# A change to a kernel

A Trainium2 kernel in raw Bass. Each change is traced through the code before it is run; then its result is given, and at the end why.

## The inputs

The reference program's inputs, by name, type and shape:

~~~text
x: float32 [8192, 128]
adj: int32 [8192, 8192]
L1_gnn_W: float32 [128, 128]
L1_gnn_a: float32 [256, 1]
L2_gnn_W: float32 [128, 128]
L2_gnn_a: float32 [256, 1]
L3_gnn_W: float32 [128, 128]
L3_gnn_a: float32 [256]
~~~

## The kernel

This version passes the check below. Parts that the changes do not touch are left out, as marked.

~~~python
from contextlib import ExitStack
import concourse.bass as bass
from concourse import mybir
F32 = mybir.dt.float32
BF16 = mybir.dt.bfloat16
FP8 = mybir.dt.float8e4
I32 = mybir.dt.int32
U32 = mybir.dt.uint32
U8 = mybir.dt.uint8
U16 = mybir.dt.uint16
ALU = mybir.AluOpType
ACT = mybir.ActivationFunctionType
AXX = mybir.AxisListType.X
# ... lines 14 to 16 left out
T = N // P
WORD = 16
WPG = P // WORD
COLS = 2 * WPG
# ... lines 21 to 36 left out
TC = CI // P
# ... lines 38 to 57 left out
S = N // W
# ... lines 59 to 73 left out
def hold(eng, sem, value):
    eng.wait_ge(sem, value)
    if not isinstance(value, int):
        eng.sem_inc(SPARE[0], 1)
# ... lines 78 to 93 left out
    def __init__(self, eng, sem, base=0):
        self.eng, self.sem, self.base, self.n = eng, sem, base, 0
    def did(self, ins):
        self.n += 1
        ins.then_inc(self.sem, 1)
    def settle(self):
        if self.base + self.n > 0:
            self.eng.wait_ge(self.sem, self.base + self.n)
    def do(self, ins):
        self.did(ins)
        self.settle()
class Count:
    def __init__(self, eng, sem, start=0):
        self.eng, self.sem, self.at, self.n = eng, sem, start, 0
    def wait(self, n=1):
# ... lines 109 to 111 left out
    def did(self, ins):
        self.n += 1
        ins.then_inc(self.sem, 1)
    def settle(self):
        n, self.n = self.n, 0
        self.wait(n)
    def do(self, ins):
        self.did(ins)
        self.settle()
class Tally:
    def __init__(self, eng, sem, start=0):
        self.eng, self.sem, self.n = eng, sem, 0
        self.reg = eng.alloc_register(f"tally_{sem.name}")
        eng.reg_mov(self.reg, start)
    def wait(self, n=1):
        self.eng.reg_add(self.reg, self.reg, n)
        hold(self.eng, self.sem, self.reg)
    def did(self, ins):
        self.n += 1
        ins.then_inc(self.sem, 1)
    def settle(self):
        n, self.n = self.n, 0
        self.wait(n)
    def do(self, ins):
        self.did(ins)
        self.settle()
def neighbour_max(nc, x, adj, mask_t, x_ext, nm, deg, consts, constants):
    ident_b, ident, powers, code_no, firsts, row_no, sel, found, due, stats = consts
    nohas = found
    with ExitStack() as ctx:
        sb = lambda n, s, d: ctx.enter_context(nc.sbuf_tensor(n, s, d))
        sem = SEMS[0]
        adjb = sb("adjb", [P, PIECES, PW], I32)
        stage = sb("stage", [P, 2, T, CI], FP8)
        lone = sb("lone", [P, 2, 2, CI], FP8)
        top = sb("top", [P, 2, CI], F32)
        merged = sb("merged", [P, CI], F32)
        ring = sb("ring", [P, SLOTS, F], F32)
        xs = sb("xs", [P, 3, T, F], BF16)
        codes = sb("codes", [P, NW], F32)
        opens = sb("opens", [P, T, WPG], F32)
        top_bit = sb("top_bit", [P, 1], F32)
        keys = sb("keys", [P, NW + (DEEP - 1) * MORE], F32)
        many = sb("many", [P, MORE], F32)
        many_no = sb("many_no", [P, MORE], I32)
        many_high = sb("many_high", [P, DEEP - 1, MORE], F32)
        srt = sb("srt", [P, SRT], F32)
        base = sb("base", [P, SRT], I32)
        four = sb("four", [P, 1], I32)
        exponents = sb("exponents", [P, 1], I32)
        pad = sb("pad", [P, SRT], F32)
        junk = stats[:, :, 0]
        idx = sb("idx", [P, 2, SRT], U32)
        need = sb("need", [P, 2, 4], BF16)
        need_i = sb("need_i", [1, 2, 4], I32)
        missed = sb("missed", [P, 1], F32)
        missed_all = sb("missed_all", [P, 1], F32)
        flag = sb("flag", [P, 1], I32)
        ones = sb("ones", [P, 1], BF16)
        tp = [ctx.enter_context(nc.psum_tensor(f"tp{i}", [P, TRB, P], BF16)) for i in range(2)]
        tally = ctx.enter_context(nc.psum_tensor("tally", [P, T, COLS], F32))
        first_ps = ctx.enter_context(nc.psum_tensor("first_ps", [P, 2, CI], F32))
        sums = ctx.enter_context(nc.psum_tensor("sums", [P, 2, CI], F32))
        cnt, code_ps, before = tally[:, :, COLS - 1], tally[:, :, 0:WPG], tally[:, :, WPG:COLS - 1]
        spare_sums = tally[:, :, :].rearrange("p t c -> p (t c)")[:, 0:2 * CI].rearrange("p (a n) -> p a n", a=2)
        sums_of = lambda n, lasts: spare_sums if lasts and n > TC * 2 and n % 2 else sums[:, :, :]
        turned_ps = tp[1][:, :, :].rearrange("p a b -> p (a b)").bitcast(F32)
        need_ps = tp[1][0:1, 0, 0:8].bitcast(F32)
        high = keys[:, 0:NW]
        low_half = adjb[:, :, :].bitcast(BF16).rearrange("p h (n two) -> p h n two", two=2)[:, :, :, 0]
        constants_on_pool, constants_on_vector, again = constants(merged)
        x_in = [sem(f"x_in{k}") for k in range(XQ)]
        sel_made = sem("sel_made")
        x_copied = sem("x_copied")
        x_back = sem("x_back")
        rows_step = sem("rows_step")
        x_added = sem("x_added")
        split = sem("split")
        low_ready = sem("low_ready")
        low_in = sem("low_in")
        adj_in = [sem(f"adj_in{h}") for h in range(PIECES)]
        transposed = sem("transposed")
        evacuated = sem("evacuated")
        stage_out = [sem("stage_out0"), sem("stage_out1")]
        counted = sem("counted")
# ... lines 197 to 202 stand in the diff
        need_summed = sem("need_summed")
        need_in = sem("need_in")
        sums_ready = sem("sums_ready")
        sums_used = sem("sums_used")
        top_turned = sem("top_turned")
        top_merged = sem("top_merged")
        top_used = sem("top_used")
        dve_step = sem("dve_step")
        side_step = sem("side_step")
        ring_step = sem("ring_step")
        idx_ready = sem("idx_ready")
        upper_free = sem("upper_free")
        lower_free = sem("lower_free")
        rest_free = sem("rest_free")
        gathered = sem("gathered")
        blanked = sem("blanked")
        rest_ready = sem("rest_ready")
        missed_ready = sem("missed_ready")
        missed_shared = sem("missed_shared")
        flag_ready = sem("flag_ready")
        fb_adj = sem("fb_adj")
        fb_adj_used = sem("fb_adj_used")
        fb_x = sem("fb_x")
        fb_step = sem("fb_step")
        nm_done = sem("nm_done")
        block = ctx.enter_context(nc.Block())
        lim = xs[:, :, :, :].rearrange("p k t f -> p (k t f)").bitcast(F32)[:, 0:N]
        FJ = 32
        xb = stage[:, 0, :, :].rearrange("p a b -> p (a b)").bitcast(F32)[:, 0:FJ * F]
        fb_rows = stage[:, 1, :, :].rearrange("p a b -> p (a b)").bitcast(I32)
        tmp = stage[:, 0, :, :].rearrange("p a b -> p (a b)").bitcast(F32)[:, FJ * F:2 * FJ * F]
        x_again = adjb[:, :, :].rearrange("p h n -> p (h n)").bitcast(F32).rearrange("p (t f) -> p t f", f=F)
# ... lines 235 to 237 left out
        def _(sp):
            for h in range(PIECES):
                sp.dma_start(adjb[:, h, :], adj[0:P, h * PW:(h + 1) * PW]).then_inc(adj_in[h], 16)
            def rows(t):
                for h in range(PIECES):
                    hold(sp, transposed, (t - 1) * 8 + (h + 1) * HT)
                    sp.dma_start(adjb[:, h, :], adj[bass.ds(t * P, P), h * PW:(h + 1) * PW]).then_inc(adj_in[h], 16)
# ... lines 245 to 255 left out
            with sp.If(more != 0):
                with sp.Fori(0, T) as t:
                    hold(sp, fb_adj_used, t + 1)
                    sp.dma_start(fb_rows, adj[bass.ds(t * P, P), :]).then_inc(fb_adj, 16)
                    with sp.Fori(0, N // FJ) as s:
                        hold(sp, fb_step, (t * (N // FJ) + s) * 3 + 1)
                        sp.dma_start(
                            xb, x[bass.ds(s * FJ, FJ), :].rearrange("j f -> (j f)").partition_broadcast(P),
                        ).then_inc(fb_x, 16)
        @block.gpsimd
        def _(pool):
# ... lines 267 to 287 left out
            def gather(k, first, number, done):
                for s in range(first, first + number):
                    pool.indirect_dma_start(ring[:, s, :], None, x_ext,
                                            bass.IndirectOffsetOnAxis(ap=idx[:, k, s:s + 1], axis=0)).then_inc(done, 16)
# ... lines 292 to 309 left out
                hold(pool, rest_free, t + 1)
                gather(k, FIRST[1], SIZES[1], low_in)
                pool.reg_add(extra.reg, extra.reg, 16 * SIZES[1])
                hold(pool, need_in, t + 1)
                for g in range(SURE, GROUPS):
                    rows = pool.value_load(need_i[0:1, k, g - SURE:g - SURE + 1], min_val=0, max_val=P)
                    with pool.If(rows != 0):
                        gather(k, FIRST[g], SIZES[g], low_in)
                        pool.reg_add(extra.reg, extra.reg, 16 * SIZES[g])
                    with pool.If(rows == 0):
                        nc.gpsimd.memset(ring[:, FIRST[g]:FIRST[g] + SIZES[g], :], -BIG).then_inc(blanked, 1)
                        pool.reg_add(blanks.reg, blanks.reg, 1)
            with pool.Fori(0, T // 2 - 1) as it:
                tile(it * 2, 0)
                tile(it * 2 + 1, 1)
            tile(T - 2, 0, False)
            tile(T - 1, 1, False)
            report()
            pool.wait_ge(x_back, 16)
            for quad in range(NC - 1):
                at = slice(quad * TC, (quad + 1) * TC)
                pool.wait_ge(rows_step, quad + 1)
                nc.gpsimd.tensor_tensor(out=nm[:, at, :], in0=nm[:, at, :], in1=x_again[:, at, :], op=ALU.add).then_inc(x_added, 1)
            pool.wait_ge(missed_ready, 1)
            nc.gpsimd.partition_all_reduce(missed_all[:, :], missed[:, :], P, bass.bass_isa.ReduceOp.max).then_inc(missed_shared, 1)
        @block.scalar
        def _(act):
            act.sem_inc(evacuated, 2)
            act.wait_ge(opens_free, 1)
            def lone_pair(p, b):
                hold(act, first_made, p + 1)
                nc.scalar.activation(lone[:, b, :, :], first_ps[:, :, :], ACT.Relu, saturate=False).then_inc(lone_made, 1)
            def phase(t, q, k, turn=True, needs=True, pairs=None, quad=None):
# ... lines 343 to 349 stand in the diff
                                act.wait_ge(stage_out[q], quad * STORES * 16)
                        hold(act, transposed, t * 8 + e + 1)
                        nc.scalar.activation(stage[:, q, e * TRB:(e + 1) * TRB, k * P:(k + 1) * P],
                                             tp[e % 2][:, :, :].bitcast(U16), ACT.Sign, saturate=False).then_inc(evacuated, 1)
# ... lines 354 to 360 stand in the diff
            def store(quad, piece):
                if piece == 0:
                    act.wait_ge(evacuated, 2 + (quad + 1) * TC * 8)
                g = T // STORES
                rows = mask_t[quad, :, piece * g * CI:(piece + 1) * g * CI]
                act.dma_start(rows, stage[:, quad % 2, piece * g:(piece + 1) * g, :].rearrange("p a b -> p (a b)").bitcast(U8)).then_inc(stage_out[quad % 2], 16)
            for k in range(TC):
                phase(k, 0, k, needs=k >= 2, pairs=(-8, {8}) if k == TC - 1 else None, quad=0)
            for k in range(TC):
                phase(TC + k, 1, k, pairs=(8 * k, set(range(1, 9))), quad=0)
            for it in range(1, NC // 2):
                for q in range(2):
                    for k in range(TC):
                        phase((it * 2 + q) * TC + k, q, k, pairs=((it * 2 + q - 1) * 32 + 8 * k, set(range(1, 9))), quad=it)
            for k in range(TC):
                phase(T + k, 0, k, turn=False, needs=k < 2, pairs=((NC - 1) * 32 + 8 * k, set(range(1, 9 if k < TC - 1 else 8))))
            for q in range(2):
                act.wait_ge(stage_out[q], NC // 2 * STORES * 16)
            act.wait_ge(missed_shared, 1)
            nc.scalar.activation(flag[:, :], missed_all[:, :], ACT.Copy).then_inc(flag_ready, 1)
        @block.tensor
        def _(pe):
            pe.wait_ge(again, 5)
            def turn(t, e):
                if e % HT == 0:
                    hold(pe, adj_in[e // HT], (t + 1) * 16)
                pe.wait_ge(evacuated, t * 8 + e + 1)
                for i in range(TRB):
                    j = (e * TRB + i) * P
                    last = nc.tensor.transpose(tp[e % 2][:, i, :], low_half[:, j // PW, j % PW:j % PW + P], ident_b[:, :])
                last.then_inc(transposed, 1)
            def rows_in_need(s, k, turns):
                hold(pe, evacuated, (s + 2) * 8 + NEED_AT + 2 if turns else T * 8 + 2)
                hold(pe, need_made, s + 1)
                nc.tensor.matmul(need_ps, ones[:, :], need[:, k % 2, :], start=True, stop=True).then_inc(need_summed, 1)
            def count(q, k, e):
                for g in range(e * TRB, (e + 1) * TRB):
                    last = nc.tensor.matmul(tally[:, g, :], stage[:, q, g, k * P:(k + 1) * P], powers[:, :], start=True, stop=True)
                return last
            def firsts_of(p, q, n):
                hold(pe, lone_made, p)
                for a in range(2):
                    last = nc.tensor.matmul(first_ps[:, a, :], firsts[:, :], stage[:, q, 2 * n + a, :], start=True, stop=True)
                last.then_inc(first_made, 1)
            def sum_pair(p, b, n, lasts=False):
# ... lines 406 to 411 stand in the diff
                out = sums_of(n, lasts)
                for a in range(2):
                    for part_ in range(3):
                        last = nc.tensor.matmul(out[:, a, :], xs[:, part_, 2 * n + a, :], lone[:, b, a, :], start=(part_ == 0), stop=(part_ == 2))
                last.then_inc(sums_ready, 1)
            def turn_top(quad):
                hold(pe, top_merged, quad + 1)
                for k in range(TC):
                    last = nc.tensor.transpose(turned_ps[:, k * P:(k + 1) * P], merged[:, k * P:(k + 1) * P], ident[:, :])
# ... lines 421 to 431 stand in the diff
                            hold(pe, top_used, quad)
                        rows_in_need(t - 2, k, turns)
                    n = 8 * k + e
                    if quad is not None:
                        p = quad * 32 + n
                        if k == 0 and e == 0 and tops:
                            firsts_of(p + 1, 1 - q, n + 1)
                            sum_pair(p, n % 2, n)
                            hold(pe, evacuated, t * 8 + 2 if turns else T * 8 + 2)
                            turn_top(quad - 1)
                        else:
                            if n + 1 < 32:
                                firsts_of(p + 1, 1 - q, n + 1)
                            elif turns:
                                firsts_of(p + 1, q, 0)
                            sum_pair(p, n % 2, n, not turns)
                    elif k == TC - 1 and e == 7:
                        hold(pe, evacuated, t * 8 + 8 + 2)
# ... lines 450 to 458 stand in the diff
                        if e == 7:
                            last.then_inc(counted, 1)
            for k in range(TC):
                phase(k, 0, k, needs=k >= 2)
            for k in range(TC):
                phase(TC + k, 1, k, quad=0, tops=False)
            for it in range(1, NC // 2):
                for q in range(2):
                    for k in range(TC):
                        phase((it * 2 + q) * TC + k, q, k, quad=it * 2 + q - 1)
            for k in range(TC):
                phase(T + k, 0, k, turns=False, needs=k < 2, quad=NC - 1)
            turn_top(NC - 1)
        @block.vector
        def _(dve):
            constants_on_vector(dve)
            dve.sem_inc(sums_used, 1)
            dve.sem_inc(cnt_used, 1)
            steps = Steps(dve, dve_step)
            side = Steps(dve, side_step)
            tree = Steps(dve, ring_step)
            nc.vector.memset(top[:, 0, 0:F], -BIG).then_inc(low_ready, 1)
            steps.do(nc.vector.memset(ones[:, :], 1.0))
            steps.do(nc.vector.memset(opens[:, :, :], TOP_BIT))
            nc.vector.memset(top_bit[:, :], TOP_BIT).then_inc(opens_free, 1)
            steps.do(nc.vector.memset(need[:, :, :], 0.0))
            steps.do(nc.vector.memset(four[:, :], 4))
            steps.do(nc.vector.memset(exponents[:, :], EXPONENT))
            def split_quarter(i):
                at = slice(i * T // XQ, (i + 1) * T // XQ)
                dve.wait_ge(x_in[i], 16)
                for k in range(3):
                    nc.vector.tensor_copy(xs[:, k, at, :], nm[:, at, :]).then_inc(split, 1)
                    dve.wait_ge(split, 5 * i + 2 * k + 1)
                    if k < 2:
                        nc.vector.tensor_tensor(out=nm[:, at, :], in0=nm[:, at, :], in1=xs[:, k, at, :], op=ALU.subtract).then_inc(split, 1)
# ... lines 495 to 508 left out
            def into(s, first, second):
                tree.settle()
                one = lambda i: nm[:, bass.ds(s, 1), :] if i is None else ring[:, i:i + 1, :]
                return nc.vector.tensor_tensor(out=nm[:, bass.ds(s, 1), :], in0=one(first), in1=one(second), op=ALU.max)
            def merge(quad):
                hold(dve, sums_used, (quad + 1) * (T // 2) + 1)
                nc.vector.tensor_tensor(out=merged[:, :], in0=top[:, 0, :], in1=top[:, 1, :], op=ALU.max).then_inc(top_merged, 1)
            def take_top(quad):
                hold(dve, top_turned, quad + 1)
                tiles = nm[:, bass.ds(quad * TC, TC), :].rearrange("p k f -> p (k f)")
                nc.vector.tensor_tensor(out=tiles, in0=tiles, in1=turned_ps, op=ALU.max).then_inc(top_used, 1)
            rows_done = Steps(dve, rows_step)
            def lowest_of(quad):
                at = slice(quad * TC, (quad + 1) * TC)
                rows_done.did(nc.vector.tensor_reduce(lowest[:, at], nm[:, at, :], axis=AXX, op=ALU.min))
            def between(n):
                if n == LOWEST_AT:
                    dve.wait_ge(top_used, NC - 1)
                    dve.wait_ge(lower_free, T - TC + 1)
                    dve.wait_ge(rest_free, T - TC + 1)
                if LOWEST_AT <= n < LOWEST_AT + NC - 1:
                    lowest_of(n - LOWEST_AT)
            def row_statistics():
                rows_done.settle()
                dve.wait_ge(x_added, NC - 1)
                for t in range(T):
                    rows_done.did(nc.vector.bn_stats(bn[:, t, :], nm[:, t, :]))
                rows_done.settle()
                for t in range(T):
                    rows_done.did(nc.vector.bn_aggr(stats[:, t, :], bn[:, t, :]))
                rows_done.settle()
            def phase(t, k, extracts=True, finishes=True, quad=None, tops=True):
                s = t - 1
                old = t - 3
                h = HALF
                tops = tops and quad is not None and k == 0
                def bits(ap):
                    return ap.bitcast(I32)
                def step(e):
                    if quad is not None:
                        pair(quad * 32 + 8 * k + e, 8 * k + e, quad == NC - 1)
                    if quad == NC - 1:
                        between(8 * k + e)
                x, y = codes[:, :], many[:, :]
# ... lines 553 to 570 stand in the diff
                    hold(dve, upper_free, old + 2)
# ... lines 572 to 580 stand in the diff
                    side.settle()
                    nc.vector.tensor_tensor(out=by_group(x), in0=code_ps, in1=by_group(high), op=ALU.subtract).then_inc(cnt_used, 1)
                if finishes:
                    into(old, 0, 2).then_inc(lower_free, 1)
                if extracts:
                    hold(dve, cnt_used, s + 2)
                    steps.do(nc.vector.tensor_scalar(bits(high), bits(x), EXPONENT, None, ALU.bitwise_and))
                    steps.did(nc.vector.tensor_tensor(out=x, in0=x, in1=high, op=ALU.subtract))
                step(2)
                if extracts:
                    steps.settle()
                    steps.did(nc.vector.tensor_tensor(out=bits(x), in0=bits(x), in1=code_no[:, :], op=ALU.bitwise_or))
                    side.did(nc.vector.tensor_tensor(out=bits(high), in0=bits(high), in1=code_no[:, :], op=ALU.bitwise_or))
                    steps.settle()
                    steps.did(nc.vector.max(out=y, in_=x))
                step(3)
                if extracts:
                    steps.settle()
                    steps.did(nc.vector.tensor_scalar(many_no[:, :], bits(y), NW - 1, None, ALU.bitwise_and))
                if finishes:
                    hold(dve, rest_ready, old + 2)
                    tree.did(larger(h, h, h + h // 2, h // 2))
                if extracts:
                    steps.settle()
                    steps.did(nc.vector.tensor_tensor(out=bits(y), in0=bits(y), in1=many_no[:, :], op=ALU.bitwise_xor))
                if finishes:
                    tree.did(larger(h, h, h + h // 4, h // 4))
                for d in range(DEEP - 1):
                    if extracts:
                        steps.settle()
                        steps.did(nc.vector.tensor_tensor(out=bits(many_high[:, d, :]), in0=bits(y), in1=exponents[:, 0:1].to_broadcast([P, MORE]), op=ALU.bitwise_and))
                    if d == 0:
                        step(4)
# ... lines 614 to 617 left out
                    if extracts:
                        steps.settle()
                        if d + 1 < DEEP - 1:
                            steps.did(nc.vector.tensor_tensor(out=y, in0=y, in1=many_high[:, d, :], op=ALU.subtract))
# ... lines 622 to 625 left out
                if extracts:
                    later = keys[:, NW:NW + (DEEP - 1) * MORE].rearrange("p (d n) -> p d n", n=MORE)
                    steps.did(nc.vector.tensor_tensor(out=bits(later), in0=bits(many_high[:, :, :]), in1=many_no[:, :].unsqueeze(1).to_broadcast([P, DEEP - 1, MORE]), op=ALU.bitwise_or))
                    side.settle()
                    steps.settle()
                    steps.did(nc.vector.max(out=srt[:, 0:8], in_=keys[:, :]))
                step(5)
                for r in range(1, SRT // 8):
                    if extracts:
                        steps.settle()
                        steps.did(nc.vector.match_replace(out=keys[:, :], in_to_replace=srt[:, 8 * r - 8:8 * r], in_values=keys[:, :], imm_value=0.0))
                        steps.settle()
                        steps.did(nc.vector.max(out=srt[:, 8 * r:8 * r + 8], in_=keys[:, :]))
                    step(5 + r)
                if extracts:
                    steps.settle()
                    steps.did(nc.vector.scalar_tensor_tensor(out=base[:, :], in0=bits(srt[:, :]), scalar=NW - 1, in1=four[:, 0:1].to_broadcast([P, SRT]), op0=ALU.bitwise_and, op1=ALU.logical_shift_left))
                    side.did(nc.vector.scalar_tensor_tensor(out=pad[:, :], in0=srt[:, :], scalar=1.0, in1=row_no[:, 0:1].to_broadcast([P, SRT]), op0=ALU.is_lt, op1=ALU.mult))
                    nc.vector.tensor_scalar(need[:, (k + 1) % 2, 0:GROUPS - SURE], srt[:, FIRST[SURE]:FIRST[-1] + 1:SIZES[SURE]], 1.0, None, ALU.is_ge).then_inc(need_made, 1)
                    steps.settle()
                    steps.did(nc.vector.scalar_tensor_tensor(out=base[:, :], in0=bits(srt[:, :]), scalar=23, in1=base[:, :], op0=ALU.logical_shift_right, op1=ALU.bitwise_xor))
                    side.settle()
                    side.did(nc.vector.tensor_reduce(found[:, bass.ds(s, 1)], pad[:, 0:SLOTS], axis=AXX, op=ALU.add))
                    steps.settle()
                    nc.vector.tensor_tensor(out=idx[:, (k + 1) % 2, :], in0=pad[:, :], in1=base[:, :], op=ALU.max).then_inc(idx_ready, 1)
            for t in range(1, TC):
                phase(t, t, finishes=t >= 3)
                for i in SPLIT_BEHIND[t]:
                    split_quarter(i)
            dve.wait_ge(low_in, 16)
            for k in range(TC):
                phase(TC + k, k, quad=0, tops=False)
            for quad in range(2, NC):
                for k in range(TC):
                    phase(quad * TC + k, k, quad=quad - 1)
            for k in range(TC):
                phase(T + k, k, extracts=k < 1, finishes=k < 3, quad=NC - 1)
            merge(NC - 1)
            take_top(NC - 1)
# ... lines 665 to 670 stand in the diff
            rows_done.settle()
            dve.wait_ge(x_back, 16)
            last = slice(T - TC, T)
            rows_done.did(nc.vector.tensor_tensor(out=nm[:, last, :], in0=nm[:, last, :], in1=x_again[:, last, :], op=ALU.add))
            steps.do(nc.vector.scalar_tensor_tensor(out=lowest, in0=lowest, scalar=0.0, in1=deg[:, :], op0=ALU.is_le, op1=ALU.mult))
            steps.do(nc.vector.tensor_scalar(lowest, lowest, 1.0, None, ALU.min))
            steps.do(nc.vector.tensor_tensor(out=due[:, :], in0=due[:, :], in1=lowest, op=ALU.max))
            nc.vector.tensor_reduce(missed[:, :], due[:, :], axis=AXX, op=ALU.max).then_inc(missed_ready, 1)
            steps.do(nc.vector.tensor_scalar(nohas[:, :], deg[:, :], 0.0, None, ALU.is_equal))
            row_statistics()
            dve.wait_ge(flag_ready, 1)
            for q in range(2):
                dve.wait_ge(stage_out[q], NC // 2 * STORES * 16)
            more = dve.value_load(flag[0:1, 0:1], min_val=0, max_val=1)
            with dve.If(more != 0):
                dve.sem_inc(fb_adj_used, 1)
                dve.sem_inc(fb_step, 1)
                chunks = N // FJ
                with dve.Fori(0, T) as t:
                    hold(dve, fb_adj, (t + 1) * 16)
                    nc.vector.tensor_scalar(lim, fb_rows, 0.0, 2.0, ALU.not_equal, ALU.mult).then_inc(nm_done, 1)
                    hold(dve, nm_done, t * 3 + 1)
                    nc.vector.tensor_scalar(lim, lim, -1.0, BIG, ALU.add, ALU.mult).then_inc(nm_done, 1)
                    nc.vector.memset(ring[:, 0, :], -BIG).then_inc(nm_done, 1)
                    hold(dve, nm_done, t * 3 + 3)
                    with dve.Fori(0, chunks) as s:
                        n = (t * chunks + s) * 3 + 1
                        hold(dve, fb_x, (t * chunks + s + 1) * 16)
                        nc.vector.tensor_tensor(
                            out=tmp.rearrange("p (j f) -> p j f", f=F), in0=xb.rearrange("p (j f) -> p j f", f=F),
                            in1=lim[:, bass.ds(s * FJ, FJ)].unsqueeze(2).to_broadcast([P, FJ, F]), op=ALU.min).then_inc(fb_step, 1)
                        hold(dve, fb_step, n + 1)
                        nc.vector.tensor_reduce(ring[:, 1, :], tmp.rearrange("p (j f) -> p f j", f=F), axis=AXX, op=ALU.max).then_inc(fb_step, 1)
# ... lines 704 to 706 left out
                    nc.vector.tensor_copy(nm[:, bass.ds(t, 1), :].rearrange("p o f -> p (o f)"), ring[:, 0, :]).then_inc(fb_adj_used, 1)
                    hold(dve, fb_adj_used, t + 2)
                rows_done.did(nc.vector.tensor_scalar(lowest, nohas[:, :], -1.0, 1.0, ALU.mult, ALU.add))
# ... lines 710 to 712 left out
                rows_done.did(nc.vector.tensor_tensor(out=nm[:, :, :], in0=nm[:, :, :], in1=x_again, op=ALU.add))
                row_statistics()
def threshold_layer(nc, W1, a_src, a_dst, mask_t, xt_rows, X, stats, rstd, ident, sel):
    with ExitStack() as ctx:
        sb = lambda n, s, d: ctx.enter_context(nc.sbuf_tensor(f"{n}_1", s, d))
        sem = lambda n: SEMS[0](f"{n}_1")
# ... lines 719 to 745 left out
        with ExitStack() as pctx:
# ... lines 747 to 750 left out
            w_in, step, eps_made, rstd_made = sem("w_in"), sem("prep_step"), sem("eps_made"), sem("rstd_made")
# ... lines 752 to 770 left out
            def _(pool):
                pool.wait_ge(dm_sb, 1)
                nc.gpsimd.partition_all_reduce(D[:, :], dm[:, :], P, bass.bass_isa.ReduceOp.max).then_inc(d_all, 1)
# ... lines 774 to 811 left out
            def _(act):
                nc.scalar.preload_act_table_set(LN_EXP)
                act.wait_ge(eps_made, 1)
                nc.scalar.activation(rstd[:, :], stats[:, :, 1], ACT.Ln, bias=epsc[:, 0:1]).then_inc(rstd_made, 1)
                act.wait_ge(rstd_made, 1)
                nc.scalar.activation(rstd[:, :], rstd[:, :], ACT.Exp, scale=-0.5).then_inc(rstd_made, 1)
                for g in range(NG):
                    act.wait_ge(tr, g + 1)
                    nc.scalar.activation(XT[:, g * CI:(g + 1) * CI], banks[g % 4][:, :], ACT.Copy).then_inc(ev, 1)
# ... lines 821 to 826 left out
            def _(dve):
                s = Steps(dve, step)
                def normalise(g):
                    for t in range(g * NORM, (g + 1) * NORM):
                        last = nc.vector.tensor_scalar(X[:, t, :], X[:, t, :], stats[:, t, 0:1], rstd[:, t:t + 1], ALU.subtract, ALU.mult)
# ... lines 832 to 847 left out
                nc.vector.tensor_reduce(dm[:, :], sdh[:, :, 1], axis=AXX, op=ALU.max).then_inc(dm_sb, 1)
# ... lines 849 to 854 left out
                s.did(nc.vector.tensor_scalar(zcol[:, :], sdh[:, :, 0], D[:, 0:1], 0.0, ALU.add, ALU.max))
                s.settle()
                dve.sem_inc(nb_sb, 1)
                s.did(nc.vector.tensor_scalar(dd[:, :], sdh[:, :, 1], D[:, 0:1], None, ALU.subtract))
                s.did(nc.vector.tensor_scalar(ndd[:, :], sdh[:, :, 1], D[:, 0:1], -1.0, ALU.subtract, ALU.mult))
# ... lines 860 to 863 left out
                for src, to, first, times in ((B, kg, 0, SCALE), (G, km, 3, 1.0)):
                    s.do(nc.vector.tensor_scalar(rest[:, :], src[:, :], times, None, ALU.mult))
                    for k in range(3):
                        part = to[:, :, first + k]
                        s.do(nc.vector.tensor_copy(part, rest[:, :]))
                        if k < 2:
                            s.do(nc.vector.tensor_tensor(out=rest[:, :], in0=rest[:, :], in1=part, op=ALU.subtract))
# ... lines 871 to 928 left out
        def _(pool):
            for c in range(S):
# ... lines 931 to 937 left out
                nc.gpsimd.tensor_tensor(out=den[:, :], in0=den[:, :], in1=den3[:, :, 0], op=ALU.add).then_inc(den_made, 1)
# ... lines 939 to 941 left out
                nc.gpsimd.tensor_tensor(out=over[:, :], in0=logs[:, :], in1=zcol[:, col], op=ALU.add).then_inc(limit_step, 1)
# ... lines 943 to 945 left out
                nc.gpsimd.tensor_tensor(out=limit[:, :], in0=over[:, :], in1=logs[:, :], op=ALU.add).then_inc(limit_made, 1)
# ... lines 947 to 1030 left out
        def _(act):
            def take(c):
# ... lines 1033 to 1035 left out
                nc.scalar.activation(num[:, :, :], acc[:, :, :], ACT.Copy).then_inc(num_ready, 1)
            def rows_of(c):
# ... lines 1038 to 1040 left out
                nc.scalar.activation(qb[:, c % 2, :, :], row_ps[:, :, :], ACT.Copy).then_inc(z_made, 1)
            def signs(c, g):
# ... lines 1043 to 1047 left out
                for i in range(GT - (0 if c else 1 + g % 2)):
                    j = g * GT + i
                    nc.scalar.activation(above[:, n % AS, :, i, :], qb[:, c % 2, :, :], ACT.Sign, bias=nd[:, j:j + 1], scale=-1.0, saturate=False).then_inc(signs_made, 1)
            def keeps(c, g):
# ... lines 1052 to 1056 left out
                for i in range(GT - g % 2):
                    j = g * GT + i
                    nc.scalar.activation(u[:, n % US, :, i, :], ell[:, c % 2, :, :], ACT.Sign, bias=ndd[:, j:j + 1], saturate=False).then_inc(keeps_made, 1)
            def take_own(c):
# ... lines 1061 to 1063 left out
                nc.scalar.activation(hp[:, :, :].rearrange("p (h k) f -> p h (k f)", h=H), post_bank[:, :, :], ACT.Copy).then_inc(xw_made, 1)
# ... lines 1065 to 1067 left out
            def take_sums(c):
# ... lines 1069 to 1071 left out
                nc.scalar.activation(den7[:, :, :], den_ps[:, :, :], ACT.Copy).then_inc(den_sb, 1)
# ... lines 1073 to 1078 left out
            def logs_of(c):
# ... lines 1080 to 1083 left out
                nc.scalar.activation(den3[:, :, :].rearrange("p k n -> p (k n)"), row_ps[:, 0, 0:3 * KC], ACT.Copy).then_inc(den_taken, 1)
                act.wait_ge(den_made, 2 * c + 2)
                nc.scalar.activation(logs[:, :], den[:, :], ACT.Ln, bias=tiny[:, 0:1], scale=THR).then_inc(ln_done, 1)
            def limit_rows(c):
# ... lines 1088 to 1090 left out
                nc.scalar.activation(ell[:, c % 2, :, :], row_ps[:, :, :], ACT.Copy).then_inc(th_done, 1)
# ... lines 1092 to 1130 left out
        def _(dve):
# ... lines 1132 to 1135 left out
            def sign_here(g):
                if g >= AS:
                    dve.wait_ge(den_fed, g - AS + 1)
                for i in range(GT - 1 - g % 2, GT):
                    j = g * GT + i
                    nc.vector.tensor_scalar(above[:, g % AS, :, i, :], qb[:, 0, :, :], nd[:, j:j + 1], 1.0, ALU.is_le, ALU.subtract, saturate=False).then_inc(own_signs, 1)
# ... lines 1142 to 1149 left out
            def keep_here(c, g):
# ... lines 1151 to 1153 left out
                nc.vector.tensor_scalar(u[:, n % US, :, GT - 1, :], ell[:, c % 2, :, :], dd[:, j:j + 1], 1.0, ALU.is_gt, ALU.subtract, saturate=False).then_inc(own_keeps, 1)
# ... lines 1155 to 1175 left out
            def post(c):
                dve.wait_ge(post_ps, c + 1)
                dve.wait_ge(ratio_made, c + 1)
                for k in range(KC):
                    nc.vector.scalar_tensor_tensor(out=hp[:, k, :], in0=post_bank[:, k // TC, k % TC * F:(k % TC + 1) * F], scalar=ratio[:, c % 2, k:k + 1],
                                                   in1=hp[:, k, :], op0=ALU.mult, op1=ALU.add).then_inc(post_used, 1)
# ... lines 1182 to 1185 left out
            def rest(c, k):
                xc = X[:, c * KC:(c + 1) * KC, :]
                if k == 0:
                    dve.wait_ge(ex_done, c + 1)
                    steps.did(nc.vector.scalar_tensor_tensor(out=hp[:, :, :], in0=hp[:, :, :], scalar=0.0, in1=ex[:, :, :], op0=ALU.max, op1=ALU.add))
                elif k == 1:
                    steps.settle()
                    nc.vector.scalar_tensor_tensor(out=xc, in0=hp[:, :, :], scalar=-1.0, in1=xc, op0=ALU.add, op1=ALU.add).then_inc(rest_done, 1)
# ... lines 1194 to 1197 left out
                else:
                    steps.settle()
                    for i in range(KC):
                        steps.did(nc.vector.bn_aggr(stats[:, c * KC + i, :], bn[:, i, :]))
# ... lines 1202 to 1245 left out
def attention_layer(nc, layer, W, a_src, a_dst, mask_t, X, nohas, stats, rstd, ident, lastrow, row_scores, out=None):
    fresh = layer == 2
    with ExitStack() as ctx:
        sb = lambda n, s, d: ctx.enter_context(nc.sbuf_tensor(f"{n}_{layer}", s, d))
        def sem(n):
            return SEMS[0](f"{n}_{layer}")
# ... lines 1252 to 1272 left out
        def load_mask(sp, c, b, k):
            src = mask_t[bass.ds(c, 1), :, :].rearrange("c p (t n) -> p (c t) n", n=CI)
            sp.dma_start(m[:, b, k * QJ:(k + 1) * QJ, :].bitcast(U8), src[:, k * QJ:(k + 1) * QJ, :]).then_inc(mask_in[b][k], 16)
        with ExitStack() as pctx:
# ... lines 1277 to 1279 left out
            w_in, step, eps_made, rstd_made = psem("w_in"), psem("prep_step"), psem("eps_made"), psem("rstd_made")
# ... lines 1281 to 1301 left out
            def _(pool):
                pool.wait_ge(dm_sb, 1)
                nc.gpsimd.partition_all_reduce(D[:, :], dm[:, :], P, bass.bass_isa.ReduceOp.max).then_inc(d_all, 1)
# ... lines 1305 to 1348 left out
            def _(act):
                nc.scalar.preload_act_table_set(LN_EXP)
                if fresh:
                    act.wait_ge(eps_made, 1)
                    nc.scalar.activation(rstd[:, :], stats[:, :, 1], ACT.Ln, bias=epsc[:, 0:1]).then_inc(rstd_made, 1)
                    act.wait_ge(rstd_made, 1)
                    nc.scalar.activation(rstd[:, :], rstd[:, :], ACT.Exp, scale=-0.5).then_inc(rstd_made, 1)
                for g in range(NG):
                    act.wait_ge(tr, g + 1)
                    nc.scalar.activation(XT[:, g * CI:(g + 1) * CI], banks[g % 4][:, :], ACT.Copy).then_inc(ev, 1)
# ... lines 1359 to 1362 left out
                nc.scalar.activation(turned_scores[:, :], banks[7][0:T, 0:P], ACT.Copy).then_inc(sd_rows, 1)
            @block.vector
            def _(dve):
                s = Steps(dve, step)
                def normalise(g):
                    for t in range(g * NORM, (g + 1) * NORM):
                        last = nc.vector.tensor_scalar(X[:, t, :], X[:, t, :], stats[:, t, 0:1], rstd[:, t:t + 1], ALU.subtract, ALU.mult)
                    last.then_inc(x_ready, 1)
                s.do(nc.vector.tensor_tensor(out=cm[:, :], in0=ident[:, :], in1=lastrow[:, :], op=ALU.subtract))
# ... lines 1372 to 1390 left out
                s.do(nc.vector.tensor_reduce(zc[:, :], XT[:, :], axis=AXX, op=ALU.add))
# ... lines 1392 to 1396 left out
                nc.vector.tensor_reduce(dm[:, :], sdh[:, :, 1], axis=AXX, op=ALU.max).then_inc(dm_sb, 1)
# ... lines 1398 to 1437 left out
        def _(sp):
            def store(c):
                hold(sp, x_normed, (c + 1) * TC)
                col = bass.ds(c * TC, TC)
                sp.dma_start(out.rearrange("(t p) f -> p t f", p=P)[:, col, :], X[:, col, :]).then_inc(out_written, 16)
            def load_rows(c, b):
                sp.dma_start(z[:, b, :], row_scores[bass.ds(c * CI, CI)].partition_broadcast(P)).then_inc(z_in[b], 16)
            load_rows(1, 1)
            with sp.Fori(0, NC // 2 - 1) as it:
                for b in range(2):
# ... lines 1448 to 1452 left out
                    if out is not None:
                        store(it * 2 + b)
            if out is not None:
# ... lines 1456 to 1459 left out
        def _(pool):
            def for_lone(c, b):
                nc.gpsimd.tensor_tensor(out=lone_part[:, b, :, :], in0=mean_w[:, :].unsqueeze(1).to_broadcast([P, TC, F]),
                                        in1=nohas[:, bass.ds(c * TC, TC)].unsqueeze(2).to_broadcast([P, TC, F]), op=ALU.mult).then_inc(lone_made, 1)
# ... lines 1464 to 1470 left out
        def _(pe):
            def row_terms(c):
                nc.tensor.matmul(row_bank[:, :], Urep[:, :], XT[:, bass.ds(c * CI, CI)], start=True, stop=True).then_inc(z_ps, 1)
# ... lines 1474 to 1495 left out
        def _(act):
            def take(c, b):
                hold(act, w_used, WR + (c + 1) * T)
                hold(act, num_used, c + 1)
                nc.scalar.activation(num[:, :], acc[b][:, :], ACT.Copy).then_inc(num_ready, 1)
# ... lines 1501 to 1529 left out
        def _(dve):
# ... lines 1531 to 1536 left out
            def post(c, b):
# ... lines 1538 to 1541 left out
                for k in range(2):
                    s.did(nc.vector.tensor_tensor(out=rd[:, 2 * k:2 * k + 2], in0=hb[k][:, :].rearrange("p (a n) -> p a n", a=2)[:, :, F],
                                                  in1=nohas[:, bass.ds(c * TC + 2 * k, 2)], op=ALU.add))
# ... lines 1545 to 1547 left out
                for k in range(TC):
                    s.did(nc.vector.scalar_tensor_tensor(out=hp[:, k, :], in0=raw[k][:, 0:F], scalar=rd[:, k:k + 1],
                                                         in1=lone_part[:, b, k, :], op0=ALU.mult, op1=ALU.add))
# ... lines 1551 to 1553 left out
            def post_rest(c, b):
# ... lines 1555 to 1558 left out
                s.do(nc.vector.scalar_tensor_tensor(out=hp[:, :, :], in0=hp[:, :, :], scalar=0.0, in1=ex, op0=ALU.max, op1=ALU.add))
                xc = X[:, bass.ds(c * TC, TC), :]
                s.do(nc.vector.scalar_tensor_tensor(out=xc, in0=hp[:, :, :], scalar=-1.0, in1=xc, op0=ALU.add, op1=ALU.add))
                for k in range(TC):
                    last = nc.vector.bn_stats(bn[:, k, :], X[:, bass.ds(c * TC + k, 1), :].rearrange("p o f -> p (o f)"))
# ... lines 1564 to 1566 left out
            def standardise(c):
                hold(dve, rs_made, c * 2 + 2)
                hold(dve, mv_made, (c + 1) * TC)
                for k in range(TC):
                    xk = X[:, bass.ds(c * TC + k, 1), :].rearrange("p o f -> p (o f)")
                    nc.vector.tensor_scalar(xk, xk, mv[:, k, 0:1], rs[:, k:k + 1], ALU.subtract, ALU.mult).then_inc(x_normed, 1)
# ... lines 1573 to 1602 left out
def program(nc, x, adj, W1, a1, W2, a2, W3, a3, out):
# ... lines 1604 to 1607 left out
    with ExitStack() as ctx:
        SPARE[:] = [ctx.enter_context(nc.semaphore("spare"))]
        sb = lambda n, s, d: ctx.enter_context(nc.sbuf_tensor(n, s, d))
        X = sb("X", [P, T, F], F32)
        ident = sb("ident", [P, P], F32)
        lastrow = sb("lastrow", [P, P], F32)
        deg = sb("deg", [P, T], F32)
        nohas = sb("nohas", [P, T], F32)
        stats = sb("stats", [P, T, 2], F32)
        rstd = sb("rstd", [P, T], F32)
        sel = sb("sel", [P, 3, 1], F32)
        with Phase(nc), ExitStack() as c0:
# ... lines 1620 to 1668 left out
            neighbour_max(nc, x, adj, mask_t, x_ext, X, deg, (ident_b, ident, powers, code_no, firsts, row_no, sel, nohas, rstd, stats), constants)
        with Phase(nc):
            threshold_layer(nc, W1, a1[0:F, :], a1[F:2 * F, :], mask_t, xt_rows, X, stats, rstd, ident, sel)
        with Phase(nc):
            attention_layer(nc, 2, W2, a2[0:F, :], a2[F:2 * F, :], mask_t, X, nohas, stats, rstd, ident, lastrow, row_scores[0, :])
        with Phase(nc):
            attention_layer(nc, 3, W3, a3[F:2 * F, :], a3[0:F, :], mask_t, X, nohas, stats, rstd, ident, lastrow, row_scores[1, :], out)
# ... lines 1676 to 1692 left out
~~~

## The check

Each version is built for the chip and then run in the instruction-level simulator with its race detector on. The run must end, and the outputs must be finite and agree with the reference within bounds. A version can fail by a data race, a semaphore race, a deadlock, NaN or inf, wrong values, a read of memory that it has not written, or a refusal by the build. The simulator fills memory that was never written with NaN and refuses most reads of bytes that still belong to an earlier tile.

## Change 1, to the kernel above

~~~diff
--- before.py
+++ after.py
@@ -197,6 +197,7 @@
         opens_made = sem("opens_made")
         opens_free = sem("opens_free")
         cnt_used = sem("cnt_used")
+        degrees_made = sem("degrees_made")
         first_made = sem("first_made")
         lone_made = sem("lone_made")
         need_made = sem("need_made")
@@ -343,7 +344,15 @@
                 if 1 <= t <= T:
                     act.wait_ge(counted, t)
                     nc.scalar.activation(opens[:, :, 1:WPG], before, ACT.Relu, bias=top_bit[:, 0:1], scale=-TOP_BIT).then_inc(opens_made, 1)
+                    if t > 1:
+                        act.wait_ge(degrees_made, 2 * t - 2)
+                    nc.scalar.activation(junk, cnt, ACT.Copy, accum_out=deg[:, t - 1:t]).then_inc(degrees_made, 1)
+                    act.wait_ge(degrees_made, 2 * t - 1)
+                    nc.scalar.activation(junk, cnt, ACT.Sign, accum_out=due[:, t - 1:t], saturate=False).then_inc(degrees_made, 1)
                 for e in range(8):
+                    lone_first = turn and k == 0 and e == 1 and t >= 2 * TC
+                    if lone_first:
+                        lone_pair(pairs[0] + e + 1, (e + 1) % 2)
                     if turn:
                         if k == 0 and e == 0:
                             if quad > 0:
@@ -354,7 +363,7 @@
                     if e == NEED_AT and needs:
                         hold(act, need_summed, t - 1)
                         nc.scalar.activation(need_i[0:1, k % 2, :], need_ps, ACT.Copy).then_inc(need_in, 1)
-                    if pairs is not None and e + 1 in pairs[1]:
+                    if pairs is not None and e + 1 in pairs[1] and not lone_first:
                         lone_pair(pairs[0] + e + 1, (e + 1) % 2)
                     if e in STORE_AT and t >= TC:
                         store(t // TC - 1, k * len(STORE_AT) + STORE_AT.index(e))
@@ -406,6 +415,7 @@
                 hold(pe, lone_made, p + 1)
                 if lasts and n == TC * 2 + 1:
                     pe.wait_ge(cnt_used, T + 1)
+                    pe.wait_ge(degrees_made, 2 * T)
                 hold(pe, sums_used, p if lasts and n > TC * 2 else p + 1)
                 if p == 0:
                     pe.wait_ge(split, 5 * XQ)
@@ -421,11 +431,10 @@
                 last.then_inc(top_turned, 1)
             def phase(t, q, k, turns=True, needs=True, quad=None, tops=True):
                 for e in range(8):
-                    if turns:
+                    behind_top = e == 1 and k == 0 and quad is not None and tops
+                    if turns and not behind_top:
                         if e == NEED_AT + 1 and needs:
                             hold(pe, need_in, t - 1)
-                        if e == 1 and k == 0 and quad is not None and tops:
-                            hold(pe, top_used, quad)
                         turn(t, e)
                     if e == NEED_AT and needs:
                         if not turns and k == 0:
@@ -450,9 +459,14 @@
                         for a in range(2):
                             last = nc.tensor.matmul(first_ps[:, a, :], firsts[:, :], stage[:, q, a, :], start=True, stop=True)
                         last.then_inc(first_made, 1)
+                    if turns and behind_top:
+                        hold(pe, top_used, quad)
+                        turn(t, e)
                     if turns and e >= 2:
                         if e == 2:
                             hold(pe, cnt_used, t + 1)
+                            if t > 0:
+                                pe.wait_ge(degrees_made, 2 * t)
                         hold(pe, evacuated, t * 8 + COUNT_AT[e][-1] + 1 + 2)
                         for block_ in COUNT_AT[e]:
                             last = count(q, k, block_)
@@ -553,18 +567,17 @@
                 by_group = lambda ap: ap.rearrange("p (g w) -> p g w", w=WPG)
                 if tops:
                     merge(quad - 1)
+                    hold(dve, top_merged, quad)
+                    step(0)
                 if finishes:
                     hold(dve, gathered, (old + 1) * 16 * SIZES[0])
                     larger(0, 0, h // 2, h // 2).then_inc(upper_free, 1)
+                if not tops:
+                    step(0)
                 if extracts:
                     hold(dve, counted, s + 1)
                     hold(dve, opens_made, s + 1)
                     steps.did(nc.vector.tensor_tensor(out=bits(by_group(high)), in0=bits(code_ps), in1=bits(opens[:, :, :]), op=ALU.bitwise_and))
-                    side.did(nc.vector.tensor_scalar(junk, cnt, -1.0, 0.0, ALU.add, ALU.max))
-                    side.did(nc.vector.tensor_reduce(deg[:, bass.ds(s, 1)], cnt, axis=AXX, op=ALU.add))
-                if tops:
-                    hold(dve, top_merged, quad)
-                step(0)
                 if tops:
                     take_top(quad - 1)
                 if finishes:
@@ -572,9 +585,6 @@
                     tree.did(larger(0, 0, h // 4, h // 4))
                 if finishes:
                     tree.did(larger(0, 0, 1, 1))
-                if extracts:
-                    side.settle()
-                    side.did(nc.vector.tensor_reduce(due[:, bass.ds(s, 1)], junk, axis=AXX, op=ALU.add))
                 step(1)
                 if extracts:
                     steps.settle()
@@ -665,6 +675,8 @@
             dve.wait_ge(top_used, NC)
             steps.settle()
             side.settle()
+            dve.wait_ge(degrees_made, 2 * T)
+            steps.do(nc.vector.tensor_tensor(out=due[:, :], in0=deg[:, :], in1=due[:, :], op=ALU.subtract))
             steps.do(nc.vector.tensor_scalar(due[:, :], due[:, :], -1.0, float(SLOTS), ALU.mult, ALU.add))
             steps.did(nc.vector.scalar_tensor_tensor(out=due[:, :], in0=due[:, :], scalar=row_no[:, 0:1], in1=found[:, :], op0=ALU.mult, op1=ALU.not_equal))
             lowest_of(NC - 1)
~~~

### Trace

1. The hunks, in order.
 - A new semaphore `degrees_made`.
 - ACT phase: two activations read `cnt` (PSUM `tally`), write `junk` and accumulate into `deg` and `due`. `lone_pair` moves ahead of the evacuation at k=0, e=1, t>=8.
 - ACT: `not lone_first` guards the old place.
 - PE `sum_pair`: an extra wait before the first spare-bank use.
 - PE phase: the `top_used` hold and `turn` at e=1 move behind the pair work, and the count gains a `degrees_made` wait.
 - DVE phase: `step(0)` moves, and the `junk`, `deg` and `due` work goes.
 - DVE tail: a wait for 2*T, then `due = deg - due`.

2. Sizes. `turned_ps` spans CI fp32 inside one `tp` tile, and spare sums of 2*CI floats cover `tally`. With P=128 and WORD=16, WPG=8 and COLS=16. T=64, TC=4, CI=512, NC=16 and TRB=8 fit: `tally` takes 64*16*4 = 4096 bytes, or two banks, and the other PSUM tensors take six. SBUF does not grow.

3. Arithmetic of the degrees. The old `due` was the sum of max(cnt-1, 0). The new pair gives deg = sum(cnt) and due = sum(sign(cnt)). For counts >= 0, deg minus due equals the old sum. The integers are small, so fp32 is exact. The tail subtracts before the unchanged `due` line, so the values agree, on the reading that `accum_out` delivers the sum.

4. Legality. ACT may read PSUM and give an accumulator output. `cnt` is [P,64] at step 16 and `junk` is [P,64] at step 2, so the shapes match. `t` is a Python integer on ACT (`range` loops), so `deg[:, t-1:t]` is static. Columns 0..63 are written for t=1..64, each before the tail reads it. One more semaphore is small unless the unseen total is near the limit.

5. Does `junk` race with itself? At t=1: Copy, wait 1, Sign, count 2. At t=2: wait 2, Copy, wait 3, Sign, count 4. At t=64: wait 126, then 127, and the count ends at 128. Each write completes before the next. `row_statistics` later writes `stats` through `bn_aggr`, after `dve.wait_ge(degrees_made, 2 * T)` = 128, so that is ordered too. Where `lowest` lies is left out.

6. Is `tally` overwritten early? The PE count in phase t starts at e=2, behind `hold(pe, cnt_used, t + 1)` and now `degrees_made` >= 2*t. At t=1 that is 2, at t=63 it is 126. The ACT increments reaching 2*t come at its phase t start, which needs `counted` t, given by PE phase t-1. No cycle. The spare sums first write at n=9, in phase T+1, behind 128, which ACT reaches in phase T. Closed by those waits.

7. What does DVE read of `tally` meanwhile? DVE holds `opens_made` s+1 and reads `code_ps` for the AND, then for the subtract. ACT increments `opens_made` on the Relu and goes on to Copy and Sign over `cnt` in the same banks. Nothing printed orders these ACT reads with the DVE reads. Formerly the `cnt` reads were on DVE itself, and the ACT Relu came before `opens_made`. The bytes differ and both sides only read, so no value in the simulator can depend on the order. The Trainium skill (PSUM page) states that ScalarE-read against VectorE-read on one bank and quadrant raises a collision on silicon. Whether the race detector treats two reads as a conflict is not settled by the code; this stays open as a risk.

8. Removed DVE waits. `side.settle()` before the subtract stays. The removed `side` items wrote only `junk`, `deg` and `due`. `Steps` counts by `did`, so the tallies remain consistent. `opens` is rewritten at ACT phase t+1 only after `counted` t+1, which follows `cnt_used`, hence after the AND.

9. DVE `step(0)` with tops, first at t=8 (quad=1). `merge(0)` holds `sums_used` 33, then `hold(dve, top_merged, 1)`, then `pair(32, ...)`. The pair may rewrite `top` only after the merge has read it, and the hold gives that. Without tops, `step(0)` follows `larger`, before the AND; the two touch separate data.

10. PE at t=8. e=0: `turn`, `firsts_of(33)`, `sum_pair(32)`, `turn_top(0)`. e=1: `firsts_of(34)` needs `lone_made` 34, whose last item is ACT `lone_pair(33)` at e=0. `sum_pair(33)` needs `lone_made` 34 and `sums_used` 34; the latter is 1 plus pairs 0..32, and pair 32 is the DVE `step(0)` just moved ahead. Then `top_used` 1 and `turn(8, 1)`.

11. ACT at t=8, e=1: `lone_pair(34)` waits `first_made` 35, which `firsts_of(34)` gives before PE waits for `top_used`. It then waits `transposed` 8*8+2. DVE reaches `take_top(0)` needing `counted` 8 (PE phase 7), `opens_made` 8 (ACT start of phase 8) and `gathered` for an older tile. None needs PE's e=1 turn. At t=60 the pattern repeats with larger counts. At t=64 `turn=False`, so the early lone pair and the late turn are both skipped. No cycle.

12. Could the moved turn skip `need_in`? The hold at e == NEED_AT+1 is skipped only if NEED_AT is 0. `need_ps` shares `tp[1]` with `turned_ps`, and `turn_top` writes it at e=0 of tops phases, with no `need_in` wait printed there; NEED_AT=0 would have raced already in the passing kernel. So NEED_AT is not 0, and e=1 loses nothing. `tp[1]` itself is guarded: `top_used` precedes the turn.

13. Weighing. Semaphore counts, buffer reuse and the reordered pair work close. The riskiest new access is ACT's read of `cnt` beside DVE's read of `code_ps`. Against overwriting, `pe.wait_ge(degrees_made, 2 * t)` closes it; between the two readers only a detector that counts read against read would object. The forecast is a pass, with a bank conflict as the main alternative.

Verdict before the run: it passes the check (chance of passing: 66 in 100).

### Result

The version failed with a data race.

~~~text
PsumBankConflict: PSUM bank conflict (core 0): DVE READ(tally) and the earlier Activation READ(tally) both use PSUM bank 2, partitions 0-31, and nothing orders them: the earlier instruction is Activation instruction #10 and engine DVE is only synchronized with Activation instructions through #9.
Prior Instruction I-1069 : ACT Activation out=[dt.float32@stats_set:[[128, 128], [2, 64]], dt.float32@deg_set:[[64, 128], [1, 1]]] in=[dt.float32@tally_set+15:[[1024, 128], [16, 64]], 0, 1, 0] func=ActivationFunctionType.Copy  update:S[degrees_made]++1
Current Instruction I-19404 : DVE TensorTensor wait:S[opens_made]>=1 out=[dt.int32@keys_set:[[536, 128], [1, 512]]] in=[dt.int32@tally_set:[[1024, 128], [16, 64], [1, 8]], dt.int32@opens_set:[[512, 128], [1, 512]]] op=AluOpType.bitwise_and  update:S[dve_step]++1
~~~

## Trying a fix

Step 7 already found this. The Copy into `deg`, Activation #10, reads bank 2 of `tally` after `opens_made` is raised, so the DVE `bitwise_and` waiting for `opens_made` 1 covers only #9. DVE must also wait out Copy and Sign: `degrees_made` at 2*(s+1), which covers the later subtract too.

~~~diff
--- before.py
+++ after.py
@@ -578,4 +578,5 @@
                     hold(dve, counted, s + 1)
                     hold(dve, opens_made, s + 1)
+                    hold(dve, degrees_made, 2 * s + 2)
                     steps.did(nc.vector.tensor_tensor(out=bits(by_group(high)), in0=bits(code_ps), in1=bits(opens[:, :, :]), op=ALU.bitwise_and))
                 if tops:
~~~

ACT reaches 2*(s+1) at the start of phase s+1 without needing that phase's DVE work, so no cycle appears. The next ACT reads follow `cnt_used`, the PE count and `counted`, which orders the other direction; s = 63 asks for 128, the final total. No memory is added. The remaining risk is a hidden fault in `accum_out`, in `lowest` whose place is unseen, or in the moved pair work. A pass is likely. Chance of passing: 84 in 100.

The patched version passed the check.

The run confirms that the added `degrees_made` hold ends the reported race and that the check finds no second fault; the patched version was not run on a chip. The patch cures the fault: DVE's AND and subtract now follow Copy and Sign. It gives up the overlap of those reads, and DVE's work behind the hold waits for them too; the degree work itself stays on ACT. PE's waits for `degrees_made` are now implied by `cnt_used`, which DVE raises after the new hold.

## Why change 1 failed

The rule goes by bank and quadrant, not by bytes, and counts reads against reads; the message applies it, and the Trainium skill's PSUM page states it. Before the change, program order on DVE, the Relu's own `opens_made` and, for the next tile's Relu, `cnt_used` and `counted` kept the printed readers of `tally` apart. On a chip an overlap would raise `PSUM_COLLISION` and mostly return wrong data, by that page; not run.

The trace in hindsight. Step 7 reached the exact pair, "Nothing printed orders these ACT reads with the DVE reads", and quoted the silicon rule, then left it open because "no value in the simulator can depend on the order". Step 13 assumed that two readers might not count, and its "only a detector that counts read against read would object" is false by the silicon rule that step 7 had cited. With `opens_made` incremented by the Relu, ahead of the Copy, the forecast should have been a failure by a bank conflict, from the first tile.

Step 13 was right that `pe.wait_ge(degrees_made, 2 * t)` closes the read against overwriting. That line orders PE's overwrite, not DVE's read, so it could not carry the forecast of a pass.

Step 12 argued that NEED_AT is not 0 because the passing kernel "would have raced already", which rests on the passing run and not on a printed line. The recounts of steps 5, 6, 9 and 10 hold.

To carry over. When a PSUM access is added or moves from one engine to another, check that every other engine's access to the same bank and quadrant, reads included, is ordered against it; a semaphore raised by an earlier instruction does not cover an access issued after that instruction.
